# A change to a kernel

A Trainium2 kernel in raw Bass. Each change is traced through the code before it is run; then its result is given, and at the end why.

## The inputs

The reference program's inputs, by name, type and shape:

~~~text
x: float32 [2, 1024, 256]
ctx_1024: float32 [2, 77, 256]
mask_BxS2_bf0: bool [2, 77]
g_xattn: float32 [1]
g_ffn: float32 [1]
L0_xattn_wq: float32 [256, 256]
L0_xattn_bq: float32 [256]
L0_xattn_wk: float32 [256, 256]
L0_xattn_bk: float32 [256]
L0_xattn_wv: float32 [256, 256]
L0_xattn_bv: float32 [256]
L0_xattn_wo: float32 [256, 256]
L0_xattn_bo: float32 [256]
L0_ffn_Wr: float32 [256, 8]
L0_ffn_br: float32 [8]
L0_ffn_ln_g: float32 [256]
L0_ffn_ln_b: float32 [256]
L0_ffn_W1: float32 [8, 256, 1024]
L0_ffn_b1: float32 [8, 1024]
L0_ffn_W2: float32 [8, 1024, 256]
L0_ffn_b2: float32 [8, 256]
~~~

## The kernel

This version passes the check below. Parts that the changes do not touch are left out, as marked.

~~~python
from contextlib import ExitStack
import concourse.bass as bass
from concourse import mybir
F32 = mybir.dt.float32
F32R = mybir.dt.float32r
BF16 = mybir.dt.bfloat16
I32 = mybir.dt.int32
U8 = mybir.dt.uint8
ALU = mybir.AluOpType
ACT = mybir.ActivationFunctionType
AX = mybir.AxisListType
B, S, D = 2, 1024, 256
H, DH = 16, 16
LK = 77
E, F = 8, 1024
T = B * S
NT = T // 128
TPB = NT // B
NS = NT + E - 1
NC = 10
HK = H * LK
PW = 520
NEG = -1.0e30
EPS = 1e-5
WARM = 9
WARM0 = 8
ROUND = 1.5 * 2.0 ** 30
CONST_COLS = [
    ("ident", 128), ("bdm", 8), ("causal", LK),
    ("e8", 8), ("tri128", 64), ("k128", 24), ("tri8", 64), ("iota23", NS), ("iota128", 128),
    ("pcol", 1), ("p32", 1), ("t1", NT), ("mhalf", 1),
]
CONST_AT = {}
_at = 0
for _n, _w in CONST_COLS:
    CONST_AT[_n] = (_at, _at + _w)
    _at += _w
CONST_W = _at
def chunk_head(c):
    return min((128 * c) // LK, H - 3)
class Queues:
    def __init__(self, sems):
        self.sems = sems
        self.items = {k: [] for k in sems}
        self.count = {k: 0 for k in sems}
        self.level = 0
        self.only_if = None
    def put(self, eng, fn, *waits, inc=True):
        self.items[eng].append((fn, [w for w in waits if w is not None], inc, self.level, self.only_if))
        if inc:
            self.count[eng] += 1
        return (self.sems[eng], self.count[eng])
    def emit(self, name, eng, goes_on=None, otherwise=None, holds=None, tick=None):
# ... lines 54 to 56 left out
        def run(items):
            for fn, waits, inc, *_ in items:
                need = {}
                for sem, v in waits:
                    if passed.get(id(sem), 0) < v and need.get(id(sem), (None, 0))[1] < v:
                        need[id(sem)] = (sem, v)
                for sem, v in need.values():
                    eng.wait_ge(sem, v)
                    passed[id(sem)] = v
                ins = fn(eng)
                if inc:
                    ins.then_inc(self.sems[name], 1)
        items, at = self.items[name], 0
        while at < len(items):
            level, only_if = items[at][3:]
            while len(arms) < level:
                arms.append(eng.If(goes_on(len(arms) + 1)))
                arms[-1].__enter__()
            end = at
            while end < len(items) and items[end][3:] == (level, only_if):
                end += 1
            if only_if is None:
                run(items[at:end])
            else:
                before = dict(passed)
                with eng.If(holds(only_if)):
                    run(items[at:end])
                passed = before
                with eng.Else():
                    tick(eng, ticked).then_inc(self.sems[name], sum(i[2] for i in items[at:end]))
                ticked += 1
            at = end
        while arms:
            n = len(arms)
# ... lines 91 to 94 left out
def flamingo(nc, x, ctx_in, mask, g_x, g_f, wq, bq, wk, bk, wv, bv, wo, bo,
             Wr, br, ln_g, ln_b, W1, b1, W2, b2, consts, sel, out):
    scratch = nc.dram_tensor("rows_dram", [T, PW], F32, kind="Internal").ap()
    x_rows = x.rearrange("b s d -> (b s) d")
    out_rows = out.rearrange("b s d -> (b s) d")
    with ExitStack() as ctx:
        tiles_only = ExitStack()
        def sb(name, shape, dt=F32, to=ctx):
            return to.enter_context(nc.sbuf_tensor(name, shape, dt))
        def sbt(name, shape, dt=F32):
            return sb(name, shape, dt, tiles_only)
        def sem(name):
            return ctx.enter_context(nc.semaphore(name))
        W1s = sb("W1s", [128, E * 2048])
        W2s = sb("W2s", [128, E * 2048])
        cst = sb("cst", [128, CONST_W])
        bcol = sb("bcol", [128, 8])
        idxg = sb("idxg", [128, NS], I32)
        idxs = sb("idxs", [128, NS], I32)
# ... lines 114 to 119 left out
        xs = sbt("xs", [128, NT, D])
        wT = {n: sbt(f"{n}T", [128, 2, D]) for n in ("wq", "wo")}
        bob = sbt("bob", [128, D])
        brb = sbt("brb", [128, E])
# ... lines 124 to 132 left out
        VB = sbt("VB", [128, B, NC, 51])
# ... lines 134 to 141 left out
        XX = sbt("XX", [128, 4, 128])
        QT = sbt("QT", [128, 2, 128])
        mx = sbt("mx", [128, 2, H])
        Pb = sbt("Pb", [128, 2, NC * 128])
        PT = sbt("PT", [128, 2, NC, 128])
        rden = sbt("rden", [128, 2, H])
        On = sbt("On", [128, D])
        OT = sbt("OT", [128, 2, 128])
        xl = sbt("xl", [128, 2, D])
        xh = sbt("xh", [128, 2, D])
        Lg = sbt("Lg", [128, 2, 4, E])
        oh = sbt("oh", [128, NT, E], BF16)
        dsp = xh[:, :, :].rearrange("p n d -> p (n d)")
        at = {"W1": [W1s, 6 * 2048], "W2": [W2s, 6 * 2048]}
        def stage(w, n, parts=128):
            buf, lo = at[w]
            at[w][1] = lo + n
            return buf[0:parts, lo:lo + n]
        wr4 = {n: stage("W1", 512).rearrange("p (k d) -> p k d", k=2) for n in ("wk", "wq", "wv", "wo")}
        for n in ("wk", "wv"):
            wT[n] = stage("W1", 512).rearrange("p (k d) -> p k d", k=2)
        bvb = stage("W1", D)
# ... lines 164 to 168 left out
        KT = stage("W2", 2 * LK).rearrange("p (m k) -> p m k", m=2)
        CV = stage("W2", 2 * B * LK).rearrange("p (k b n) -> p k b n", k=2, b=B)
        vnat = stage("W2", B * H * 17, LK).rearrange("p (b h w) -> p b h w", b=B, w=17)
        brow = stage("W2", 128, 4)
        KI = stage("W2", B * LK).rearrange("p (b k) -> p b k", b=B)
        upper = stage("W1", 128)
        bst = W2s[:, 5 * 2048:5 * 2048 + F + D]
        brow2 = W2s[0:4, 5 * 2048 + F + D:5 * 2048 + F + D + 128]
        bvv = W1s[0:LK, 5 * 2048:5 * 2048 + B * D].rearrange("p (b d) -> p b d", b=B)
        def cv(name):
            a, b_ = CONST_AT[name]
            return cst[:, a:b_]
        ident = cv("ident")
        pS = ctx.enter_context(nc.psum_tensor("pS", [128, 4, 512], F32))
        pT = ctx.enter_context(nc.psum_tensor("pT", [128, 2, 512], F32))
        pA = ctx.enter_context(nc.psum_tensor("pA", [128, 512], F32))
        pB = ctx.enter_context(nc.psum_tensor("pB", [128, 512], F32))
        q = Queues({n: sem(f"s_{n}") for n in ("pe", "act", "dve", "pool", "sp")})
        put = q.put
        dsem = {}
        def load(eng, key, dst, src, *waits):
            s = dsem[key] = sem(f"d_{key}")
            put(eng, lambda e: e.dma_start(dst, src).then_inc(s, 16), *waits, inc=False)
            return (s, 16)
        def mm(o, l, r, *waits, start=True, stop=True, inc=True, skip=False):
            return put("pe", lambda e: e.matmul(o, l, r, start=start, stop=stop, skip_group_check=skip),
                       *waits, inc=inc)
        def tr(o, i, *waits, inc=True, idn=None):
            n = i.shape[0]
            idn = ident if idn is None else idn
            return put("pe", lambda e: e.transpose(o, i, idn[0:n, 0:n]), *waits, inc=inc)
        def cp(eng, o, i, *waits):
            if eng == "act":
                return put("act", lambda e: e.activation(o, i, ACT.Copy), *waits)
            return put(eng, lambda e: e.tensor_copy(o, i), *waits)
        def act(o, i, f, *waits, **kw):
            return put("act", lambda e: e.activation(o, i, f, **kw), *waits)
        def ts(eng, o, i, s1, s2, o0, o1, *waits):
            if o1 is None:
                return put(eng, lambda e: e.tensor_scalar(o, i, s1, None, o0), *waits)
            return put(eng, lambda e: e.tensor_scalar(o, i, s1, s2, o0, o1), *waits)
        def tt(eng, o, a, b_, op, *waits):
            return put(eng, lambda e: e.tensor_tensor(o, a, b_, op), *waits)
        def stt(o, a, s, b_, o0, o1, *waits):
            return put("dve", lambda e: e.scalar_tensor_tensor(out=o, in0=a, scalar=s, in1=b_, op0=o0, op1=o1),
                       *waits)
        def red(o, i, op, *waits):
            return put("dve", lambda e: e.tensor_reduce(o, i, AX.X, op), *waits)
        w_nat = {"wq": wq, "wk": wk, "wv": wv, "wo": wo}
        def load_w(eng, n):
            return load(eng, n, wr4[n], w_nat[n].rearrange("(k p) d -> p k d", p=128))
        def load_x(lo, hi):
            t = load("sp", f"x{lo}", xs[:, lo:hi, :], x_rows[128 * lo:128 * hi, :].rearrange("(t p) d -> p t d", p=128))
            d_x.update({i: t for i in range(lo, hi)})
        d_w, d_x, d_bc = {}, {}, {}
        d_id = load("act", "id", ident, consts[:, 0:128])
        d_ctx = load("sp", "ctx", ctxs, ctx_in.rearrange("b k d -> k b d"))
        d_w["wk"] = load_w("sp", "wk")
        d_mr = load("sp", "mr", maskr[:, :], mask.rearrange("b k -> (b k)").partition_broadcast(128))
        for j, (n, a) in enumerate((("bq", bq), ("bk", bk))):
            d_bc[n] = load("pool", n, brow[2 * j:2 * j + 2, :], a.rearrange("(k p) -> k p", p=128))
        bqc, bkc, lgc, lbc = (bcol[:, 2 * j:2 * j + 2] for j in range(4))
        d_bv = load("pool", "bv", bvb, bv.partition_broadcast(128))
        load_x(0, 1)
        d_w["wq"] = load_w("sp", "wq")
        d_cst = load("sp", "cst", cst[:, 128:CONST_W], consts[:, 128:CONST_W])
        load_x(1, 2)
        d_w["wv"] = load_w("sp", "wv")
        d_sel = load("sp", "sel", selv, sel[0:LK, 0:NC * 128])
        load_x(2, 4)
# ... lines 239 to 244 left out
        d_wr = load("sp", "wr", wrs[:, :, :], Wr.rearrange("(k p) e -> p k e", p=128))
        d_ln = [load("sp", n, brow2[2 * j:2 * j + 2, :], a.rearrange("(k p) -> k p", p=128))
                for j, (n, a) in enumerate((("lng", ln_g), ("lnb", ln_b)))]
        for c in range(1, 4):
# ... lines 249 to 251 left out
        def load_expert(e_, waits=(), then=()):
            d_W1.append(load("sp", f"W1_{e_}", W1s[:, 2048 * e_:2048 * e_ + 2048].rearrange("p (k f) -> p k f", k=2),
                             W1[e_].rearrange("(k p) f -> p k f", p=128), *waits))
            waits = list(waits) + list(then)
            d_W2.append(load("sp", f"W2_{e_}", W2s[:, 2048 * e_:2048 * e_ + 2048].rearrange("p (k f) -> p k f", k=8),
                             W2[e_].rearrange("(k p) f -> p k f", p=128), *waits))
        t_one = put("dve", lambda e: e.memset(onesb[:, :], 1.0))
        t = put("dve", lambda e: e.memset(bst, 0.0))
        d_bst = []
        for r in (0, 64, 96):
            d_bst += [load("sp", f"b1_{r}", bst[r:r + E, 0:F], b1, t), load("sp", f"b2_{r}", bst[r:r + E, F:F + D], b2, t)]
        for e_ in range(5):
            load_expert(e_)
        v2 = valid[:, :, :].rearrange("p b k -> p (b k)")
        nb, nall, aall, nbc, rn, oma = (vm[:, 0:2], vm[:, 2:3], vm[:, 3:4], vm[:, 4:6], vm[:, 6:8], vm[:, 8:9])
        free = {"A": None, "B": None, "S0": None, "S1": None, "T0": None, "T1": None}
        bank = {"A": pA, "B": pB, "S0": pS[:, 0, :], "S1": pS[:, 2, :], "T0": pT[:, 0, :], "T1": pT[:, 1, :]}
        tok = {}
        mhalf = cv("mhalf")
        def ln1(i):
            j = i % 4
            t = put("dve", lambda e: e.bn_stats(st[:, j, 0:6], xs[:, i, :]), d_x[i])
            t = put("dve", lambda e: e.bn_aggr(mv1[:, j, 0:2], st[:, j, 0:6]), t)
            t = ts("pool", mv1[:, j, 2:3], mv1[:, j, 1:2], EPS, None, ALU.add, None, t)
            tok["r1", i] = tt("pool", mv1[:, j, 3:4], mv1[:, j, 2:3], mhalf, ALU.pow, t, d_cst)
        def ln1b_xh(i):
            j = i % 4
            tok["xh", i] = ts("dve", xh[:, i % 2, :], xs[:, i, :], mv1[:, j, 0:1], mv1[:, j, 3:4], ALU.subtract,
                              ALU.mult, tok["r1", i], tok.get(("xT_pe", i - 2)))
        def ln1b_xb(i):
            tok["xb", i] = tt("pool", xs[:, i, :], xs[:, i, :], bob[:, :], ALU.add, tok["xh", i], t_bo)
        def w_transposed(n, bk_, eng):
            for k in range(2):
                for m in range(2):
                    t = tr(bank[bk_][:, 256 * k + 128 * m:256 * k + 128 * m + 128],
                           wr4[n][:, m, 128 * k:128 * k + 128], d_w[n], free[bk_], d_id, inc=(k == 1 and m == 1))
            dst, src = wT[n][:, :, :].rearrange("p k d -> p (k d)"), bank[bk_]
            if n == "wo":
                t_wT[n] = act(dst, src[:, :], ACT.Copy, t, t_tg, scale=tg[:, 0:1])
            else:
                t_wT[n] = cp(eng, dst, src[:, :], t)
            free[bk_] = t_wT[n]
        def warm(n, *waits):
            for _ in range(n):
                mm(pS[:, 3, :].rearrange("p (a b) -> p a b", a=4), onesb[:, :],
                   onesb[:, :].unsqueeze(1).broadcast_to([128, 4, 128]), t_one, *waits, inc=False)
        t_wT = {}
        warm(WARM0)
        for b in range(B):
            for k in range(2):
                t = tr(pA[:, 160 * k + LK * b:160 * k + LK * b + LK], ctxs[0:LK, b, 128 * k:128 * k + 128],
                       d_ctx, d_id, inc=(b == B - 1 and k == 1))
        pctx = pA[:, 0:320].rearrange("p (k n) -> p k n", k=2)[:, :, 0:B * LK]
        t_ctxT = cp("act", ctxT, pctx, t)
        w_transposed("wk", "T0", "act")
        t_v = ts("dve", v2, maskr[:, :], -1.0, 1.0, ALU.mult, ALU.add, d_mr)
        t_nb = red(nb, valid[:, :, :], ALU.add, t_v)
        csum, cmean = vm[:, 10:14], vm[:, 14:18]
        t_cv = tt("dve", CV.rearrange("p k b n -> p k (b n)"), pctx, v2.unsqueeze(1).broadcast_to([128, 2, B * LK]),
                  ALU.mult, t_ctxT, t_v)
        free["A"] = t_cv
        u = ts("dve", nbc, nb, 1.0, None, ALU.max, None, t_nb)
        t = red(csum.rearrange("p (k b) -> p k b", k=2), CV, ALU.add, t_cv)
        t_rn = put("dve", lambda e: e.reciprocal(rn, nbc), u)
        t_inv = ts("dve", KI, valid[:, :, :], -1.0, 1.0, ALU.mult, ALU.add, t_v)
        t_mean = tt("dve", cmean.rearrange("p (k b) -> p k b", k=2), csum.rearrange("p (k b) -> p k b", k=2),
                    rn.unsqueeze(1).broadcast_to([128, 2, B]), ALU.mult, t, t_rn)
        t = tt("dve", nall, nb[:, 0:1], nb[:, 1:2], ALU.add, t_nb)
        for k in range(2):
            for b in range(B):
                t_ck = stt(CV[:, k, b, :], KI[:, b, :], cmean[:, 2 * k + b:2 * k + b + 1], CV[:, k, b, :],
                           ALU.mult, ALU.add, t_mean, t_inv)
        t_a = ts("dve", aall, nall, 0.0, None, ALU.is_equal, None, t)
        t_bt = tr(pS[:, 2, 0:4], brow, *d_bc.values(), d_id)
        for b in range(B):
            t_vt = tr(pB[0:LK, 32 + 32 * b:64 + 32 * b], valid[0:32, b, :], t_v, inc=(b == 1))
        t_bcol = cp("dve", bcol[:, 0:4], pS[:, 2, 0:4], t_bt)
        t_vc = free["B"] = ts(
            "dve", vcol[0:LK, :], pB[0:LK, 32:96].rearrange("p (b n) -> p b n", b=B)[:, :, 0], aall[0:LK, :],
            None, ALU.add, None, t_vt, t_a)
        t_oma = ts("dve", oma, aall, -NEG, NEG, ALU.mult, ALU.add, t_a)
        t_kp = {}
        for m in range(2):
            for k in range(2):
                t_kp[m] = mm(pS[:, m, 0:B * LK], wT["wk"][:, k, 128 * m:128 * m + 128],
                             CV[:, k, :, :].rearrange("p b n -> p (b n)"), t_wT["wk"], t_ck, start=(k == 0),
                             stop=(k == 1), inc=(k == 1))
        ln1(0)
        ln1(1)
        ln1b_xh(0)
        w_transposed("wq", "T1", "act")
        t_bias0 = {}
        def mask_bias(b):
            t = ts("dve", scr[:, 80:157], valid[:, b, :], -1.0, 1.0, ALU.mult, ALU.add, t_v, t_pois if b else None)
            t = tt("dve", scr[:, 160:160 + LK], scr[:, 80:157], cv("causal"), ALU.max, t, d_cst)
            t_bias0[b] = ts("dve", bias0[:, b, :], scr[:, 160:160 + LK], oma, None, ALU.mult, None, t, t_oma)
        mask_bias(0)
        t_kbd = {}
        blocks = cv("bdm").unsqueeze(2).broadcast_to([128, 8, LK])
        def keys(m):
            t_kbd[0, m] = stt(Kbd[:, 0, m, :].rearrange("p (j k) -> p j k", j=8),
                              pS[:, m, 0:LK].unsqueeze(1).broadcast_to([128, 8, LK]), bkc[:, m:m + 1], blocks,
                              ALU.add, ALU.mult, t_kp[m], t_bcol, d_cst)
            t_kt[m] = act(KT[:, m, :], pS[:, m, LK:2 * LK], ACT.Identity, t_kbd[0, m], t_bcol, bias=bkc[:, m:m + 1])
        def keys_1(m):
            t_kbd[1, m] = tt("pool", Kbd[:, 1, m, :].rearrange("p (j k) -> p j k", j=8),
                             KT[:, m, :].unsqueeze(1).broadcast_to([128, 8, LK]), blocks, ALU.mult, t_kt[m], d_cst)
        t_kt = {}
        def values():
            for b in range(B):
                for k in range(2):
                    t = mm(pB[0:LK, 256 * b:256 * b + 256], ctxT[:, k, LK * b:LK * b + LK], wT["wv"][:, k, :],
                           t_wT["wv"], t_ctxT, free["B"], start=(k == 0), stop=(k == 1), inc=(b == 1 and k == 1))
            return t
        def values_ready():
            for b in range(B):
                t1 = ts("pool", bvv[:, b, :], bvb[0:LK, :], vcol[0:LK, b:b + 1], None, ALU.mult, None, d_bv, t_vc)
                t1 = cp("pool", vnat[:, b, :, 16:17], vcol[0:LK, b:b + 1].unsqueeze(1).broadcast_to([LK, H, 1]), t_vc)
            return t1
        def values_out(t, t1):
            for b in range(B):
                u = stt(vnat[:, b, :, 0:16], pB[0:LK, 256 * b:256 * b + 256].rearrange("p (h d) -> p h d", h=H),
                        vcol[0:LK, b:b + 1], bvv[:, b, :].rearrange("p (h d) -> p h d", h=H), ALU.mult, ALU.add, t, t1,
                        t_vc, t_vn1)
            free["B"] = u
            return u
        def value_blocks(t2):
            for g, bk_ in ((1, "T1"), (0, "B")):
                for c in range(5 * g, 5 * g + 5):
                    h0 = chunk_head(c)
                    t = mm(bank[bk_][:, 102 * (c - 5 * g):102 * (c - 5 * g) + 102].rearrange("p (b w) -> p b w", b=B),
                           selv[:, 128 * c:128 * c + 128], vnat[:, :, h0:h0 + 3, :].rearrange("p b h w -> p b (h w)"),
                           t2, d_sel, free[bk_], inc=(c == 5 * g + 4))
                free[bk_] = u = tt(
                    "dve", VB[:, :, 5 * g:5 * g + 5, :],
                    bank[bk_][:, 0:510].rearrange("p (c b w) -> p b c w", c=5, b=B),
                    bmask.rearrange("p (c w) -> p c w", c=NC)[:, 5 * g:5 * g + 5, :].unsqueeze(1).broadcast_to(
                        [128, B, 5, 51]), ALU.mult, t, d_bm)
            return u
        def poison():
            t_pz = t_bias0[0]
            for b in range(B):
                seen = scr[:, 0:LK]
                t = stt(seen, cv("causal"), 1.0, valid[:, b, :], ALU.is_lt, ALU.mult, d_cst, t_v, t_pz)
                t = red(cz[:, 2 * b:2 * b + 1], seen, ALU.add, t)
                t_pz = tt("dve", cz[:, 2 * b:2 * b + 1], cz[:, 2 * b:2 * b + 1], aall, ALU.add, t, t_a)
                t_c1 = tt("dve", cz[:, 2 * b + 1:2 * b + 2], nb[:, b:b + 1], aall, ALU.add, t_nb)
            t = put("dve", lambda e: e.reciprocal(cz[:, :], cz[:, :]), t_c1, t_pz)
            return ts("dve", pois[:, :], cz[:, :], 0.0, None, ALU.mult, None, t)
        rsem = [sem(f"d_row{n}") for n in range(3)]
        def xx_pe(i, j):
            parts = [(0, i, "xT_pe", xh, ("xh", i))] if i < NT else []
            parts += [(2, j, "xlT_pe", xl, ("xl", j))] if j >= 0 else []
            for at, n, key, src, made in parts:
                for k in range(2):
                    t = tr(pA[:, 128 * (at + k):128 * (at + k) + 128], src[:, n % 2, 128 * k:128 * k + 128], tok[made],
                           free["A"], inc=(k == 1))
                tok[key, n] = t
            lo, hi = 128 * parts[0][0], 128 * parts[-1][0] + 256
            u = cp("act", XX[:, :, :].rearrange("p k n -> p (k n)")[:, lo:hi], pA[:, lo:hi], t,
                   tok.get(("Q_pe", i - 1)), tok.get(("lg_pe", j - 1)))
            tok["xT", i] = tok["xlT", j] = free["A"] = u
        def q_pe(i):
            for m in range(2):
                o = (pA, bank["T0"])[m][:, 0:128]
                for k in range(2):
                    t = mm(o, wT["wq"][:, k, 128 * m:128 * m + 128], XX[:, k, :], tok["xT", i],
                           free["AT"[m] + "0"[0:m]], t_wT["wq"], start=(k == 0), stop=(k == 1), inc=(k == 1))
                tok["Q", i, m] = free["AT"[m] + "0"[0:m]] = act(
                    QT[:, m, :], o, ACT.Identity, t, t_bcol, tok.get(("S_pe", i - 1, m)), bias=bqc[:, m:m + 1])
            tok["Q_pe", i] = t
        def s_pe(i, m):
            b, first = i // TPB, i % TPB == 0
            for n in range(2):
                o = pS[:, 2 * m + n, 0:308]
                t = mm(o, QT[:, m, :], Kbd[:, b, m, 308 * n:308 * n + 308], tok["Q", i, m], free[f"S{m}"], t_kbd[b, m],
                       stop=not first, inc=(n == 1 and not first))
                if first:
                    t = mm(o.rearrange("p (h k) -> p h k", h=4), identb[:, :],
                           bias0[:, b, :].unsqueeze(1).broadcast_to([128, 4, LK]), t_idb, t_bias0[b], start=False,
                           inc=(n == 1))
            tok["S_pe", i, m] = t
        def smax(i, m):
            s4 = pS[:, 2 * m:2 * m + 2, 0:308].rearrange("p n (h k) -> p n h k", h=4)
            mxv = mx[:, i % 2, 8 * m:8 * m + 8].rearrange("p (n h) -> p n h", n=2)
            tok["mx", i, m] = red(mxv, s4, ALU.max, tok["S_pe", i, m])
        def ssub(i, m):
            s4 = pS[:, 2 * m:2 * m + 2, 0:308].rearrange("p n (h k) -> p n h k", h=4)
            mxv = mx[:, i % 2, 8 * m:8 * m + 8].rearrange("p (n h) -> p n h", n=2)
            p4 = Pb[:, i % 2, 616 * m:616 * m + 616].rearrange("p (n h k) -> p n h k", n=2, h=4)
            tok["Sm", i, m] = free[f"S{m}"] = tt("dve", p4, s4, mxv.unsqueeze(3).broadcast_to([128, 2, 4, LK]),
                                                 ALU.subtract, tok["mx", i, m], tok.get(("PT_pe", i - 2)))
        def sexp(i, m):
            p2 = Pb[:, i % 2, 616 * m:616 * m + 616]
            tok["P", i, m] = act(p2, p2, ACT.Exp, tok["Sm", i, m], scale=0.25)
        def pt_pe(i, g):
            bk_ = ("T0", "T1", "T0")[g]
            cs = range(4 * g, min(4 * g + 4, NC))
            for c in cs:
                n = min(128, HK - 128 * c)
                last = min(128 * c + 127, HK - 1)
                t = tr(bank[bk_][0:n, 128 * (c - 4 * g):128 * (c - 4 * g) + 128], Pb[:, i % 2, 128 * c:128 * c + n],
                       tok["P", i, 0 if last < 616 else 1], free[bk_], inc=(c == cs[-1]))
            if g == 2:
                tok["PT_pe", i] = t
            w = tok.get(("PV_pe", i - 2))
            if g < 2:
                u = cp("act", PT[:, i % 2, 4 * g:4 * g + 4, :].rearrange("p c n -> p (c n)"), bank[bk_][:, :], t, w)
            else:
                cp("act", PT[:, i % 2, 8, :], bank[bk_][:, 0:128], t, w)
                u = cp("act", PT[0:80, i % 2, 9, :], bank[bk_][0:80, 128:256], t, w)
            tok["PT", i, g] = free[bk_] = u
        def pv_pe(i):
            b = i // TPB
            for c in range(NC):
                n = min(128, HK - 128 * c)
                h0 = chunk_head(c)
                t = mm(pB[:, 17 * h0:17 * h0 + 51], PT[0:n, i % 2, c, :], VB[0:n, b, c, :], tok["PT", i, c // 4],
                       free["B"], t_vb, start=(c == 0), stop=(c == NC - 1), inc=(c == NC - 1), skip=True)
            tok["PV_pe", i] = t
        def norm(i):
            t = tok["PV_pe", i]
            o3 = pB[:, 0:272].rearrange("p (h w) -> p h w", h=H)
            t = ts("dve", rden[:, i % 2, :].unsqueeze(2), o3[:, :, 16:17], 1e-30, None, ALU.max, None, t)
            t = put("dve", lambda e: e.reciprocal(rden[:, i % 2, :], rden[:, i % 2, :]), t)
            tok["On", i] = free["B"] = tt(
                "dve", On[:, :].rearrange("p (h d) -> p h d", h=H), o3[:, :, 0:16],
                rden[:, i % 2, :].unsqueeze(2).broadcast_to([128, H, 16]), ALU.mult, t, tok.get(("OT_pe", i - 1)))
        def ot_pe(i):
            for k in range(2):
                t = tr(pA[:, 128 * k:128 * k + 128], On[:, 128 * k:128 * k + 128], tok["On", i], free["A"],
                       inc=(k == 1))
            tok["OT_pe", i] = t
            tok["OT", i] = free["A"] = cp("act", OT[:, :, :].rearrange("p k n -> p (k n)"), pA[:, 0:256], t,
                                          tok.get(("pr_pe", i - 1)))
        def pr_pe(i):
            for k in range(2):
                t = mm(pB[:, 0:256], OT[:, k, :], wT["wo"][:, k, :], tok["OT", i], free["B"], t_wT["wo"],
                       start=(k == 0), stop=(k == 1), inc=(k == 1))
            tok["pr_pe", i] = t
        def resid(i):
            x2 = xs[:, i, :]
            tok["x2", i] = free["B"] = tt("dve", x2, pB[:, 0:256], x2, ALU.add, tok["pr_pe", i], tok["xb", i])
        def ln2(i):
            j, x2, t = i % 4, xs[:, i, :], tok["x2", i]
            t0 = put("dve", lambda e: e.bn_stats(st[:, j, 0:6], x2), t)
            t = put("dve", lambda e: e.bn_aggr(mv2[:, j, 0:2], st[:, j, 0:6]), t0)
            t = ts("pool", mv2[:, j, 2:3], mv2[:, j, 1:2], EPS, None, ALU.add, None, t)
            t_r1 = tt("pool", mv2[:, j, 3:4], mv2[:, j, 2:3], mhalf, ALU.pow, t)
            t = tt("pool", mv2[:, j, 4:5], mv2[:, j, 3:4], mv2[:, j, 3:4], ALU.mult, t_r1)
            t = tt("pool", mv2[:, j, 5:6], mv2[:, j, 4:5], mv2[:, j, 1:2], ALU.mult, t)
            t = ts("pool", mv2[:, j, 5:6], mv2[:, j, 5:6], EPS, None, ALU.add, None, t)
            t = tt("pool", mv2[:, j, 6:7], mv2[:, j, 5:6], mhalf, ALU.pow, t)
            tok["r2", i] = t
            tok["rp", i] = t_r1
        def x2row(i):
            b, first = i // TPB, i % TPB == 0
            pc = pois[:, 2 * b + (0 if first else 1):2 * b + (1 if first else 2)]
            tok["px2", i] = act(pay[:, i % 3, 256:512], xs[:, i, :], ACT.Identity, tok["x2", i], t_pois,
                                tok.get(("row", i - 3)), bias=pc)
        def xlrow(i):
            tok["xl", i] = ts("dve", xl[:, i % 2, :], xs[:, i, :], mv2[:, i % 4, 0:1], mv2[:, i % 4, 3:4], ALU.subtract,
                              ALU.mult, tok["rp", i], tok.get(("xlT_pe", i - 2)), tok.get(("z", i - 2)))
        def zrow(i):
            tok["z", i] = act(pay[:, i % 3, 0:256], xl[:, i % 2, :], ACT.Copy, tok["r2", i], tok["xl", i],
                              tok.get(("row", i - 3)), scale=mv2[:, i % 4, 6:7])
        def rt_pe(i):
            o = bank["T1"][:, 0:E]
            for k in range(2):
                t = mm(o, XX[:, 2 + k, :], wrs[:, k, :], tok["xlT", i], free["T1"], d_wr, start=(k == 0),
                       stop=(k == 1), inc=(k == 1))
            tok["lg_pe", i] = t
            tok["lg", i] = free["T1"] = tt("dve", Lg[:, i % 2, 0, :], o, brb[:, :], ALU.add, t, d_br,
                                           tok.get(("gate", i - 2)))
        def router(i):
            L0, L1, L2, L3 = (Lg[:, i % 2, n, :] for n in range(4))
            t_m = red(L3[:, 0:1], L0, ALU.max, tok["lg", i])
            t = stt(L2, L0, L3[:, 0:1], cv("e8"), ALU.is_lt, ALU.max, t_m)
            t = red(L3[:, 2:3], L2, ALU.min, t)
            tok["oh", i] = ts("dve", oh[:, i, :], cv("e8"), L3[:, 2:3], None, ALU.is_equal, None, t)
            tok["L0", i] = ts("dve", L0, L0, L3[:, 0:1], None, ALU.subtract, None, t_m, t)
        def gexp(i):
            tok["ge", i] = act(Lg[:, i % 2, 1, :], Lg[:, i % 2, 0, :], ACT.Exp, tok["L0", i],
                               accum_out=Lg[:, i % 2, 3, 1:2])
        def gate(i):
            L3, p = Lg[:, i % 2, 3, :], pay[:, i % 3, :]
            t = put("dve", lambda e: e.reciprocal(L3[:, 4:5], L3[:, 1:2]), tok["ge", i])
            t = ts("dve", p[:, 512:513], L3[:, 4:5], tg[:, 1:2], None, ALU.mult, None, t, tok.get(("row", i - 3)))
            tok["gate", i] = t
            s = rsem[i % 3]
            put("pool", lambda e: e.dma_start(scratch[128 * i:128 * i + 128, :], p).then_inc(s, 16), t,
                tok["z", i], tok["px2", i], t_pad, inc=False)
            tok["row", i] = (s, 16 * (i // 3 + 1))
        t_idb = cp("pool", identb[:, :], ident, d_id)
        t_vn1 = values_ready()
        xx_pe(0, -1)
        w_transposed("wv", "T0", "act")
        q_pe(0)
        keys(0)
        keys(1)
        free["S0"] = t_kt[1]
        ln1b_xh(1)
        def biases(step, c):
            if not 0 <= c < 5:
                return
            r = (slice(0, 128), slice(64, 128), slice(64, 128), slice(96, 128), slice(96, 128))[step]
            o, i_ = b96[r, D * c:D * c + D], bst[r, D * c:D * c + D]
            if step % 2 == 0:
                tok["b96", c] = cp("act", o, i_, *(d_bst if step == 0 else [tok["b96", c]]))
            else:
                tok["b96", c] = tt("dve", i_, i_, o, ALU.subtract, tok["b96", c])
        for n in range(NT + 3):
            here, prev, att, rtr = n < NT, 0 <= n - 1 < NT, 0 <= n - 2 < NT, 0 <= n - 3 < NT
            if here:
                s_pe(n, 0)
                smax(n, 0)
                ssub(n, 0)
            if att:
                ot_pe(n - 2)
            if here:
                sexp(n, 0)
                s_pe(n, 1)
                smax(n, 1)
            if att:
                pr_pe(n - 2)
                resid(n - 2)
            if here:
                ssub(n, 1)
            if att:
                ln2(n - 2)
            if n == 0:
                xx_pe(1, -1)
                sexp(0, 1)
                t_vn = values_out(values(), t_vn1)
                t_tg = act(tg[:, :], gx[:, :], ACT.Tanh, d_gx, d_gf)
                t_bo = ts("pool", bob[:, :], bob[:, :], tg[:, 0:1], None, ALU.mult, None, d_bo, t_tg)
                w_transposed("wo", "T1", "act")
                ln1(2)
                for i in range(2):
                    ln1b_xb(i)
                t_iob = cp("pool", iotab[:, :], cv("iota128"), d_cst)
                t_pad = put("pool", lambda e: e.memset(pay[:, :, 513:PW], 0.0))
                t_upb = cp("pool", upperb[:, :], upper, d_up)
            if n == 1:
                t_pois = poison()
            if n == 3:
                keys_1(0)
                keys_1(1)
                mask_bias(1)
                t = tr(pB[:, 0:4], brow2, *d_ln, d_id, free["B"])
                t_bcol2 = free["B"] = cp("dve", bcol[:, 4:8], pB[:, 0:4], t)
            if n + 3 < NT:
                ln1(n + 3)
            if 0 <= n - 4:
                router(n - 4)
            if prev:
                pt_pe(n - 1, 0)
                pt_pe(n - 1, 1)
            if (n and n + 1 < NT) or rtr:
                xx_pe(n + 1, n - 3)
            if prev:
                pt_pe(n - 1, 2)
            if n + 2 < NT:
                ln1b_xh(n + 2)
                ln1b_xb(n + 2)
            if att:
                xlrow(n - 2)
            if 0 < n < NT:
                sexp(n, 1)
            if rtr:
                zrow(n - 3)
            if att:
                x2row(n - 2)
            if 0 <= n - 4:
                gexp(n - 4)
            for step in range(5):
                biases(step, n - 1 - step)
            if prev:
                pv_pe(n - 1)
                norm(n - 1)
            if 0 <= n - 4:
                gate(n - 4)
            if n + 1 < NT:
                q_pe(n + 1)
            if n == 0:
                t_vb = value_blocks(t_vn)
            if rtr:
                rt_pe(n - 3)
        router(NT - 1)
        gexp(NT - 1)
        gate(NT - 1)
        for e_ in (5, 6, 7):
            load_expert(e_, (tok["b96", 4], t_vb, t_bcol2, t_upb, t_pois, t_bias0[1], t_kbd[1, 1], t_kbd[0, 1], *t_wT.values(),
                             tok["px2", 2 * e_ - 3]), (tok["px2", 2 * e_ - 2],))
        t_oh = tok["oh", NT - 1]
        rk = pS[:, 0, 0:128].rearrange("p (i e) -> p i e", e=E)
        cnt = pT[:, 0, 0:E]
        for i in range(NT):
            t = mm(cnt, onesb[:, :], oh[:, i, :], t_oh, t_one, free["T0"], start=(i == 0), stop=(i == NT - 1),
                   inc=(i == NT - 1))
        t_cnt = t
        t = mm(rk, upperb[:, :], oh[:, :, :], t_upb, free["S0"], stop=False, inc=False, skip=True)
        for n in range(1, NT):
            t = mm(rk[:, n:NT, :], onesb[:, :], oh[:, 0:NT - n, :], start=False, stop=(n == NT - 1),
# ... lines 656 to 685 left out
        R = XX[:, :, :].rearrange("p b c -> p (b c)").bitcast(BF16)[:, 0:NT * 2 * NS].rearrange(
            "p (i v s) -> p i v s", v=2, s=NS)
        t_R0 = act(R[:, :, 0, :], ohs, ACT.Copy, t_ohs, tok["Q_pe", NT - 1], tok["lg_pe", NT - 1], scale=cv("pcol"))
        t_R1 = tt("pool", R[:, :, 1, :], ohs, cv("t1").unsqueeze(2).broadcast_to([128, NT, NS]), ALU.mult, t_ohs,
                  tok["Q_pe", NT - 1], tok["lg_pe", NT - 1])
        ohr = Pb[:, 1, :].bitcast(BF16)[:, 0:NT * 128].rearrange("p (i r) -> p i r", r=128)
        ids = pT[:, 1, 0:NS]
        for i in range(NT):
            t = ts("dve", ohr[:, i, :], iotab[:, :], rr[:, i:i + 1], None, ALU.is_equal, None, t_rr, t_iob,
                   tok["PT_pe", NT - 1])
            for v in range(2):
                t_ids = mm(ids, ohr[:, i, :], R[:, i, v, :], t, t_R0, t_R1, free["T1"], start=(i == 0 and v == 0),
                           stop=(i == NT - 1 and v == 1))
        for n in range(WARM):
            mm(pS[:, 2, :], b96[:, 0:128], b96[:, 0:512], tok["b96", 4], tok["S_pe", NT - 1, 1], free["S1"],
               inc=(n == WARM - 1))
        emp = dsp[:, 192:192 + NS]
        t_ig = ts("dve", idxg[:, :], ids, -128.0, 0.0, ALU.add, ALU.max, t_ids)
        t = ts("dve", emp, ids, 128.0, 8192.0, ALU.is_lt, ALU.mult, t_ids)
        t_is = free["T0"] = free["T1"] = stt(idxs[:, :], ids, -128.0, emp, ALU.add, ALU.add, t)
        t = tt("dve", t8, tiles_by, cv("tri8").rearrange("p (e k) -> p e k", e=E), ALU.mult, t_tiles, t_s)
        t_ends = red(ends, t8, ALU.add, t)
# ... lines 708 to 712 left out
        t_ef = ts("dve", ef, ef, float(E - 1), None, ALU.min, None, t)
        cp("dve", slot_e[:, NS:NS + 1], ends[:, E - 1:E], t_ends)
        put("dve", lambda e: e.tensor_tensor(slot_new[:, 1:NS], ef[:, 1:NS], ef[:, 0:NS - 1], ALU.not_equal), t_ef)
        t_se = cp("dve", slot_e[:, 0:NS], ef, t_ef)
        t_ohe = ts("dve", ohe[:, :], ef, cv("p32"), None, ALU.is_equal, None, t_ef)
        free["S0"], free["S1"] = t_rank, None
        tiles_only.close()
        zin = [sb(f"zin{n}", [128, PW]) for n in range(6)]
        NZ = len(zin)
# ... lines 722 to 732 left out
        def gather(s):
            put("pool", lambda e: e.indirect_dma_start(
                zin[s % NZ][:, :], None, scratch, bass.IndirectOffsetOnAxis(ap=idxg[:, s:s + 1], axis=0)
            ).then_inc(gsem[s % NZ], 16), t_ig, *last_row, tok.get(("y", s - NZ)), tok.get(("zT_pe", s - NZ)),
                tok["S_pe", NT - 1, 1], inc=False)
            tok["g", s] = (gsem[s % NZ], 16 * (s // NZ + 1))
        tiles_done = [tok["px2", NT - 1], tok["xl", NT - 1], tok["z", NT - 1], tok["xlT_pe", NT - 1], tok["pr_pe", NT - 1],
                      tok["PV_pe", NT - 1], tok["OT_pe", NT - 1], tok["lg_pe", NT - 1], tok["xb", NT - 1], t_ids, t_ohe,
                      t_is, t_se, *(tok["b96", c] for c in range(5))]
        def zT_pe(s):
            for k in range(2):
                t = tr(pA[:, 128 * k:128 * k + 128], zin[s % NZ][:, 128 * k:128 * k + 128], tok["g", s], free["A"],
                       inc=(k == 1))
            tok["zT_pe", s] = t
            for k in range(2):
                u = act(znf[:, 128 * k:128 * k + 128], pA[:, 128 * k:128 * k + 128], ACT.Identity, t,
                        tok.get(("zl", s - 1)), t_ids, t_bcol2, scale=lgc[:, k:k + 1], bias=lbc[:, k:k + 1])
            free["A"] = u
            hi, lo = (v[:, :] for v in zn[s % 2])
            by = ("act", "dve") if s < 2 else ("pool", "pool")
            t = cp(by[0], hi, znf[:, :], u, tok.get(("h_pe", s - 2, 1)), t_ids)
            tok["zl", s] = tt(by[1], lo, znf[:, :], hi, ALU.subtract, t)
        def reg(name, s):
            def ld(e):
                regs[name, s] = e.value_load(slot_e[0:1, s:s + 1], min_val=0, max_val=E - 1)
                if s:
                    regs[name, s, "new"] = e.value_load(slot_new[0:1, s:s + 1], min_val=0, max_val=1)
            put(name, ld, t_se, inc=False)
        def high_low(s, n, W, at, w, hi, lo, low_by, first, *waits):
            done = tiles_done if s == 0 else []
            def src(name):
                return W[:, bass.ds(regs[name, s] * 2048 + at, w)]
            t = put("act", lambda e: e.activation(hi, src("act"), ACT.Copy), *waits, *done, *(first if s == 0 else []))
            return put(low_by, lambda e: e.tensor_tensor(lo, src(low_by), hi, ALU.subtract), t, *waits, *done,
                       *(first if s == 0 else []))
        def split_W1(s, n):
            if n == 0:
                for name in ("act", "dve", "pool"):
                    reg(name, s)
            q.only_if = s or None
            for k in range(2):
                tok["W1", s, n, k] = high_low(s, n, W1s, 1024 * k + 512 * n, 512, W1p[0][k][n][:, :], W1p[1][k][n][:, :],
                                              "pool" if n == k == 1 else "dve", d_W1, tok.get(("h_pe", s - 1, n)))
            q.only_if = None
        def split_W2(s):
            q.only_if = s or None
            for c in range(4):
                tok["W2", s, c] = high_low(s, c, W2s, 512 * c, 512, W2p[0][c][:, :], W2p[1][c][:, :],
                                           "pool" if c == 3 else "dve", d_W2, tok.get(("y_pe", s - 1, c // 2)))
            q.only_if = None
        def h_pe(s, n):
            o = pS[:, 2 * (s % 2) + n, :]
            mm(o, ohe[:, s:s + 1].broadcast_to([128, 128]), b96[:, 512 * n:512 * n + 512], t_ohe, tok["b96", 4],
               free[f"h{s % 2}{n}"], stop=False, inc=False)
            for k in range(2):
                for a, b_ in ((0, 0), (0, 1), (1, 0)):
                    t = mm(o, zn[s % 2][a][:, 128 * k:128 * k + 128], W1p[b_][k][n][:, :], tok["zl", s],
                           tok["W1", s, n, k], start=False, stop=(k == 1 and a == 1), inc=(k == 1 and a == 1))
            tok["h_pe", s, n] = t
        def h_relu(s, n):
            o, w = pS[:, 2 * (s % 2) + n, :], hA[(2 * s + n) % 3][:, :]
            was = tok.get(("hT_pe", (2 * s + n - 3) // 2, (2 * s + n - 3) % 2))
            if n == 0:
                u = act(w, o, ACT.Relu, tok["h_pe", s, n], was, t_ids)
            else:
                u = ts("dve", w, o, 0.0, None, ALU.max, None, tok["h_pe", s, n], was, t_ids)
            tok["h", s, n] = free[f"h{s % 2}{n}"] = u
        def hT_pe(s, n):
            bk_ = f"T{n}"
            for c in range(4):
                t = tr(bank[bk_][:, 128 * c:128 * c + 128], hA[(2 * s + n) % 3][:, 128 * c:128 * c + 128],
                       tok["h", s, n], free[bk_], inc=(c == 3))
            tok["hT_pe", s, n] = t
            hi, lo = (v[:, 512 * n:512 * n + 512] for v in hT)
            u = tok["hTh", s, n] = cp("act", hi, bank[bk_], t, tok.get(("y_pe", s - 1, n)), t_ids)
            tok["hT", s, n] = free[bk_] = tt("dve", lo, bank[bk_], hi, ALU.subtract, u)
# ... lines 809 to 841 left out
        def load_used(name):
            def ld(e):
                used[name] = e.value_load(slot_e[0:1, NS:NS + 1], min_val=NT, max_val=NS)
            return ld
# ... lines 846 to 868 left out
        def goes_on(name):
            return lambda n: used[name] > NT + n - 1
        def no_more(e, n):
            for s in (NT + n - 3, NT + n - 2):
                e.wait_ge(*tok["o", s])
            for s in range(NT + n - 1, min(NT + n + 3, NS)):
                e.wait_ge(*tok["g", s])
        def holds(name):
            return lambda s: regs[name, s, "new"] > 0
        def tick_act(e, n):
            return e.activation(ticks[0][0:1, n:n + 1], cst[0:1, 0:1], ACT.Copy)
        def tick_dve(e, n):
            return e.memset(ticks[1][0:1, n:n + 1], 0.0)
        def tick_pool(e, n):
            return e.memset(ticks[2][:, n:n + 1], 0.0)
        block = ctx.enter_context(nc.Block())
        @block.sync
        def _(e):
            q.emit("sp", e)
        @block.gpsimd
        def _(e):
            q.emit("pool", e, goes_on("pool"), no_more, holds("pool"), tick_pool)
        @block.scalar
        def _(e):
            q.emit("act", e, goes_on("act"), None, holds("act"), tick_act)
        @block.vector
        def _(e):
            q.emit("dve", e, goes_on("dve"), None, holds("dve"), tick_dve)
        @block.tensor
        def _(e):
            q.emit("pe", e, goes_on("pe"))
# ... lines 900 to 903 left out
    def put(name, v):
        a, b_ = CONST_AT[name]
        c[:, a:b_] = v
# ... lines 907 to 930 left out
_INS = ["x", "ctx_1024", "mask_BxS2_bf0", "g_xattn", "g_ffn", "L0_xattn_wq", "L0_xattn_bq", "L0_xattn_wk",
        "L0_xattn_bk", "L0_xattn_wv", "L0_xattn_bv", "L0_xattn_wo", "L0_xattn_bo", "L0_ffn_Wr", "L0_ffn_br",
        "L0_ffn_ln_g", "L0_ffn_ln_b", "L0_ffn_W1", "L0_ffn_b1", "L0_ffn_W2", "L0_ffn_b2"]
def kernel(**inputs):
# ... lines 935 to 942 left out
    for name, a in named:
        arrays[f"in_{name}_dram"] = a
        args.append(nc.dram_tensor(f"in_{name}_dram", a.shape, _mybir.dt.from_np(a.dtype), kind="ExternalInput").ap())
    args.append(nc.dram_tensor("out_0_dram", (B, S, D), F32, kind="ExternalOutput").ap())
# ... lines 947 to 950 left out
~~~

## The check

Each version is built for the chip and then run in the instruction-level simulator with its race detector on. The run must end, and the outputs must be finite and agree with the reference within bounds. A version can fail by a data race, a semaphore race, a deadlock, NaN or inf, wrong values, a read of memory that it has not written, or a refusal by the build. The simulator fills memory that was never written with NaN and refuses most reads of bytes that still belong to an earlier tile.

## Change 1, to the kernel above

~~~diff
--- before.py
+++ after.py
@@ -23,7 +23,7 @@
 NEG = -1.0e30
 EPS = 1e-5
 WARM = 9
-WARM0 = 8
+WARM0 = 6
 ROUND = 1.5 * 2.0 ** 30
 CONST_COLS = [
     ("ident", 128), ("bdm", 8), ("causal", LK),
@@ -278,6 +278,18 @@
             j = i % 4
             tok["xh", i] = ts("dve", xh[:, i % 2, :], xs[:, i, :], mv1[:, j, 0:1], mv1[:, j, 3:4], ALU.subtract,
                               ALU.mult, tok["r1", i], tok.get(("xT_pe", i - 2)))
+        def xx_pe(i, j):
+            parts = [(0, i, "xT_pe", xh, ("xh", i))] if i < NT else []
+            parts += [(2, j, "xlT_pe", xl, ("xl", j))] if j >= 0 else []
+            for at, n, key, src, made in parts:
+                for k in range(2):
+                    t = tr(pA[:, 128 * (at + k):128 * (at + k) + 128], src[:, n % 2, 128 * k:128 * k + 128], tok[made],
+                           free["A"], inc=(k == 1))
+                tok[key, n] = t
+            lo, hi = 128 * parts[0][0], 128 * parts[-1][0] + 256
+            u = cp("act", XX[:, :, :].rearrange("p k n -> p (k n)")[:, lo:hi], pA[:, lo:hi], t,
+                   tok.get(("Q_pe", i - 1)), tok.get(("lg_pe", j - 1)))
+            tok["xT", i] = tok["xlT", j] = free["A"] = u
         def ln1b_xb(i):
             tok["xb", i] = tt("pool", xs[:, i, :], xs[:, i, :], bob[:, :], ALU.add, tok["xh", i], t_bo)
         def w_transposed(n, bk_, eng):
@@ -311,12 +323,14 @@
                   ALU.mult, t_ctxT, t_v)
         free["A"] = t_cv
         u = ts("dve", nbc, nb, 1.0, None, ALU.max, None, t_nb)
+        ln1(0)
         t = red(csum.rearrange("p (k b) -> p k b", k=2), CV, ALU.add, t_cv)
         t_rn = put("dve", lambda e: e.reciprocal(rn, nbc), u)
         t_inv = ts("dve", KI, valid[:, :, :], -1.0, 1.0, ALU.mult, ALU.add, t_v)
         t_mean = tt("dve", cmean.rearrange("p (k b) -> p k b", k=2), csum.rearrange("p (k b) -> p k b", k=2),
                     rn.unsqueeze(1).broadcast_to([128, 2, B]), ALU.mult, t, t_rn)
         t = tt("dve", nall, nb[:, 0:1], nb[:, 1:2], ALU.add, t_nb)
+        ln1b_xh(0)
         for k in range(2):
             for b in range(B):
                 t_ck = stt(CV[:, k, b, :], KI[:, b, :], cmean[:, 2 * k + b:2 * k + b + 1], CV[:, k, b, :],
@@ -330,22 +344,19 @@
             "dve", vcol[0:LK, :], pB[0:LK, 32:96].rearrange("p (b n) -> p b n", b=B)[:, :, 0], aall[0:LK, :],
             None, ALU.add, None, t_vt, t_a)
         t_oma = ts("dve", oma, aall, -NEG, NEG, ALU.mult, ALU.add, t_a)
+        w_transposed("wq", "T1", "act")
+        xx_pe(0, -1)
         t_kp = {}
         for m in range(2):
             for k in range(2):
                 t_kp[m] = mm(pS[:, m, 0:B * LK], wT["wk"][:, k, 128 * m:128 * m + 128],
                              CV[:, k, :, :].rearrange("p b n -> p (b n)"), t_wT["wk"], t_ck, start=(k == 0),
                              stop=(k == 1), inc=(k == 1))
-        ln1(0)
-        ln1(1)
-        ln1b_xh(0)
-        w_transposed("wq", "T1", "act")
         t_bias0 = {}
         def mask_bias(b):
             t = ts("dve", scr[:, 80:157], valid[:, b, :], -1.0, 1.0, ALU.mult, ALU.add, t_v, t_pois if b else None)
             t = tt("dve", scr[:, 160:160 + LK], scr[:, 80:157], cv("causal"), ALU.max, t, d_cst)
             t_bias0[b] = ts("dve", bias0[:, b, :], scr[:, 160:160 + LK], oma, None, ALU.mult, None, t, t_oma)
-        mask_bias(0)
         t_kbd = {}
         blocks = cv("bdm").unsqueeze(2).broadcast_to([128, 8, LK])
         def keys(m):
@@ -399,18 +410,6 @@
             t = put("dve", lambda e: e.reciprocal(cz[:, :], cz[:, :]), t_c1, t_pz)
             return ts("dve", pois[:, :], cz[:, :], 0.0, None, ALU.mult, None, t)
         rsem = [sem(f"d_row{n}") for n in range(3)]
-        def xx_pe(i, j):
-            parts = [(0, i, "xT_pe", xh, ("xh", i))] if i < NT else []
-            parts += [(2, j, "xlT_pe", xl, ("xl", j))] if j >= 0 else []
-            for at, n, key, src, made in parts:
-                for k in range(2):
-                    t = tr(pA[:, 128 * (at + k):128 * (at + k) + 128], src[:, n % 2, 128 * k:128 * k + 128], tok[made],
-                           free["A"], inc=(k == 1))
-                tok[key, n] = t
-            lo, hi = 128 * parts[0][0], 128 * parts[-1][0] + 256
-            u = cp("act", XX[:, :, :].rearrange("p k n -> p (k n)")[:, lo:hi], pA[:, lo:hi], t,
-                   tok.get(("Q_pe", i - 1)), tok.get(("lg_pe", j - 1)))
-            tok["xT", i] = tok["xlT", j] = free["A"] = u
         def q_pe(i):
             for m in range(2):
                 o = (pA, bank["T0"])[m][:, 0:128]
@@ -544,12 +543,13 @@
             tok["row", i] = (s, 16 * (i // 3 + 1))
         t_idb = cp("pool", identb[:, :], ident, d_id)
         t_vn1 = values_ready()
-        xx_pe(0, -1)
-        w_transposed("wv", "T0", "act")
-        q_pe(0)
         keys(0)
         keys(1)
         free["S0"] = t_kt[1]
+        w_transposed("wv", "S1", "act")
+        q_pe(0)
+        mask_bias(0)
+        ln1(1)
         ln1b_xh(1)
         def biases(step, c):
             if not 0 <= c < 5:
@@ -598,8 +598,6 @@
                 keys_1(0)
                 keys_1(1)
                 mask_bias(1)
-                t = tr(pB[:, 0:4], brow2, *d_ln, d_id, free["B"])
-                t_bcol2 = free["B"] = cp("dve", bcol[:, 4:8], pB[:, 0:4], t)
             if n + 3 < NT:
                 ln1(n + 3)
             if 0 <= n - 4:
@@ -626,6 +624,9 @@
                 gexp(n - 4)
             for step in range(5):
                 biases(step, n - 1 - step)
+            if n == 3:
+                t = tr(pB[:, 0:4], brow2, *d_ln, d_id, free["B"])
+                t_bcol2 = free["B"] = cp("dve", bcol[:, 4:8], pB[:, 0:4], t)
             if prev:
                 pv_pe(n - 1)
                 norm(n - 1)
~~~

### Trace

1. Diff, in order.
- `WARM0` 8→6: warm matmuls into pS bank 3.
- `xx_pe` is defined earlier: pA, XX, xh.
- `ln1(0)` and `ln1b_xh(0)` move up inside the DVE context-mean chain: st, mv1, xh slot 0.
- wq transposes (T1) and `xx_pe(0, -1)` move before the `t_kp` matmuls; `ln1(1)` and `mask_bias(0)` leave this place.
- After `values_ready`: keys first, then `w_transposed("wv", "S1", "act")` instead of "T0", `q_pe(0)`, `mask_bias(0)`, `ln1(1)`.
- The `brow2` transpose and `t_bcol2` copy at n=3 move from before `ln1` to just before `pv_pe`: pB, bcol.

2. `WARM0`: warm writes only `pS[:, 3, :]`, with inc=False, and nothing reads its result. Six instead of eight changes no semaphore count.

3. Names. `xx_pe` uses xh, XX, tok, free and tr, all set before its new place. `ln1` needs `mhalf`, defined just above it. `t_bias0` and `mask_bias` are defined before the late call, and `s_pe(0, 0)` runs later still. No name is missing.

4. Could the early layer norm block the queues? DVE `bn_stats` waits d_x[0]. Pool runs the EPS add and pow, waiting DVE and `d_cst`. DVE `ln1b_xh(0)` waits `tok["r1", 0]`. The printed Pool work ahead of this is DMA issue. SP issues x0 and cst without waiting on these compute steps. There is no cycle here, only a longer DVE stall.

5. `xx_pe(0, -1)` writes pA[:, 0:256]. The old readers are the ACT copy `t_ctxT` and the DVE multiply `t_cv`; `free["A"] = t_cv`, and `t_cv` itself waits `t_ctxT`. The transposes wait both `tok["xh", 0]` and `free["A"]`. The XX copy then becomes `free["A"]`, which `q_pe(0)` honours at m=0. At m=1 it uses T0, whose `free["T0"]` is the wk copy. These banks are covered.

6. The new bank for wv: is `S1` idle? `bank["S1"]` is `pS[:, 2, :]`. Its first user is `t_bt = tr(pS[:, 2, 0:4], brow, ...)`, read on DVE by `t_bcol = cp("dve", bcol[:, 0:4], pS[:, 2, 0:4], t_bt)`. No printed line sets `free["S1"]` to `t_bcol`; it is still None. The first wv transpose, k=0 m=0, writes columns 0:128 of that bank, covering 0:4. Its waits are `d_w["wv"]`, None and `d_id`.

7. Does an earlier PE wait reach `t_bcol` indirectly? DVE order is ... nall add, xh 0, four `t_ck`, `t_a`, `t_bcol`, `t_vc`, `t_oma`. PE waits after `t_bt`: `t_v` for the valid transposes; `d_w["wq"]`; `tok["xh", 0]` and `t_cv`; `t_wT["wk"]` and `t_ck`. The highest DVE value is the last `t_ck`, two increments short of `t_bcol`. The ACT value is the wk copy, issued earlier without that dependence. `keys(0)` and `keys(1)` do wait `t_bcol`, but they are DVE and ACT instructions, and PE waits for neither before the wv transposes. The wv load on SP carries no wait.

8. So PE may write pS bank 2 columns 0:4 while DVE still has to read the transposed biases there. In the old code wv went to T0 behind `free["T0"]`, and S1's next writer was `s_pe(0, 1)`, behind `t_kbd` and Q, both later than `t_bcol`. The Trainium skill's PSUM page says two engines in one bank and quadrant together raise a collision, and that the guard has to be per bank. This pair has no guard.

9. After wv: `s_pe(0, 1)` rewrites S1 with `free["S1"]` now the wv copy on ACT, and Q follows it on ACT. `values()` waits `t_wT["wv"]`. Those accesses are ordered.

10. `mask_bias(0)` later: scr 80:237 is next used by `poison`, which starts from `t_bias0[0]`. `ln1(1)` precedes `ln1b_xh(1)`. Pool's `values_ready` waits only `t_vc` and `d_bv`, so no loop appears.

11. The n=3 move: the transpose into pB waits `free["B"]`, set by `resid(1)`; the DVE copy becomes `free["B"]`, and `pv_pe(2)` waits it. `t_bcol2` exists before the expert loads and `zT_pe`. This hunk holds.

12. The finding is the unordered pair on pS bank 2: DVE read `t_bcol` against the PE wv transposes. It is missing on every schedule, whether or not timing makes the values wrong. The forecast is a data race.

Verdict before the run: it fails with a data race (chance of passing: 6 in 100).

### Result

The version failed with a data race.

~~~text
PsumBankConflict: PSUM bank conflict (core 0): PE WRITE(pS) and the earlier DVE READ(pS) both use PSUM bank 2, partitions 0-31, and nothing orders them: the earlier instruction is DVE instruction #20 and engine PE is only synchronized with DVE instructions through #18.
Prior Instruction I-4796 : DVE TensorCopy wait:S[s_pe]>=3 out=[dt.float32@bcol_set:[[8, 128], [1, 4]]] in=[dt.float32@pS_set+1024:[[2048, 128], [1, 4]]]  update:S[s_dve]++1
Current Instruction I-7787 :  PE Matmult wait:S[d_wv]>=16 out=[dt.float32@pS_set+1024:[[2048, 128], [1, 128]]] in=[dt.float32@cst_set:[[543, 128], [1, 128]], dt.float32@W1s_set+13312:[[16384, 128], [1, 128]]] start_tensor_calc=True stop_tensor_calc=True is_transpose=True tile_size=(128, 128) tile_position=(0, 0) 
~~~

## Trying a fix

Steps 6 to 8 found it. DVE #20, waiting `s_pe`>=3, is the `t_bcol` copy; the PE Matmult waiting only `d_wv` is the first wv transpose; #18 is the last `t_ck`. `free["S1"]` must carry `t_bcol`, so the per-bank guard records that reader.

~~~diff
--- before.py
+++ after.py
@@ -340,5 +340,5 @@
         for b in range(B):
             t_vt = tr(pB[0:LK, 32 + 32 * b:64 + 32 * b], valid[0:32, b, :], t_v, inc=(b == 1))
-        t_bcol = cp("dve", bcol[:, 0:4], pS[:, 2, 0:4], t_bt)
+        t_bcol = free["S1"] = cp("dve", bcol[:, 0:4], pS[:, 2, 0:4], t_bt)
         t_vc = free["B"] = ts(
             "dve", vcol[0:LK, :], pB[0:LK, 32:96].rearrange("p (b n) -> p b n", b=B)[:, :, 0], aall[0:LK, :],
~~~

The wv transposes already wait `free["S1"]`, so each now follows the `t_bcol` read; after them `free["S1"]` becomes the wv copy, as before. No count or space changes. A loop would need `t_bcol` to depend on later PE work, but it waits only `t_bt`, issued earlier on PE. The remaining risk is a second fault hidden behind this one in the other moved lines or the left-out ones; the printed orders of pA, T0, T1 and pB look covered. Chance of passing: 90 in 100.

The patched version passed the check.

The run confirms that the bank 2 read is now ordered before the wv transposes; the patched version was not run on a chip. The patch cures the fault: the guard changes, not the check. It gives up only the possible overlap of those transposes with the `t_bcol` copy and with `t_a`, which stands before it in the DVE queue, and keeps the change. Setting the token just before `w_transposed("wv", "S1", "act")` would serve too. No run tested the other hunks alone.

## Why change 1 failed

The rule is in the message and on the Trainium skill's PSUM page: two engines on one bank and quadrant must be ordered. Before the change, the next writer of that bank was `s_pe(0, 1)`, which waits `t_kbd[0, 1]`, and that waits `t_bcol`. By that page a real overlap raises a collision and can corrupt the read, so a chip is exposed whenever the timing meets; not run there.

The trace in hindsight. The forecast of a data race was right, and steps 6 to 8 decided it. A side remark is false: step 10 says that scr 80:237 "is next used by `poison`", but `poison` writes `scr[:, 0:LK]`, columns 0:77, and the next printed user of 80:237 is `mask_bias(1)`, which waits `t_pois`. The order that step 10 wanted still holds, because `poison` starts from `t_bias0[0]`. Step 8 also quotes the PSUM page too strictly: the page asks for a guard by bank and quadrant and calls a guard by bank the simple version. The finding stands, because the `t_bcol` read and the wv transposes both cover all 128 partitions of the bank. The patched version keeps the early `xx_pe`, the late `mask_bias(0)` and the moved `brow2` transpose, so the check raises no objection to what steps 4, 5, 10 and 11 closed.

To carry over. When a change moves a PE write to another PSUM bank, find the last access that each other engine makes to that bank in the quadrants written, including small one-off reads that never updated its free token, and confirm that a PE wait before the write reaches that access's increment, directly or through another engine's waits.
